# A change to a kernel

A Trainium2 kernel in raw Bass. Each change is traced through the code before it is run; then its result is given, and at the end why.

## The inputs

From the reference program:

~~~python
kernel_name = 'mk_decoder_preln_d2_seqx_r8_8fcdd1'
~~~

The reference program's inputs, by name, type and shape:

~~~text
x: float32 [2, 256, 512]
ctx_4096: float32 [2, 512, 512]
L0_xattn_x1_scale: float32 [1]
L0_xattn_x1_zp: float32 [1]
L0_xattn_x2_scale: float32 [1]
L0_xattn_x2_zp: float32 [1]
L0_ffn_w_gate: float32 [1376, 512]
L0_ffn_w_up: float32 [1376, 512]
L0_ffn_w_down: float32 [512, 1376]
L1_attn_freqs_cos: float32 [1, 64]
L1_attn_freqs_sin: float32 [1, 64]
L1_attn_wq: float32 [4096, 512]
L1_attn_wk: float32 [1024, 512]
L1_attn_wv: float32 [1024, 512]
L1_attn_wo: float32 [512, 4096]
L1_attn_k_cache: float32 [128, 32, 8, 128]
L1_attn_v_cache: float32 [128, 32, 8, 128]
L1_attn_block_idx: int32 [16]
L1_xattn_Wq: float32 [1536, 512]
L1_xattn_Wk: float32 [384, 512]
L1_xattn_Wv: float32 [384, 512]
L1_xattn_Wo: float32 [512, 1536]
L1_ffn_gate_w: float32 [512, 8]
L1_ffn_expert_w: float32 [8, 512, 512]
~~~

## The kernel

This version passes the check below. Parts that the changes do not touch are left out, as marked.

~~~python
from contextlib import ExitStack
import numpy as np
import concourse.bass as bass
from concourse import mybir
F32, BF16, U32, I32 = mybir.dt.float32, mybir.dt.bfloat16, mybir.dt.uint32, mybir.dt.int32
F8, FR = mybir.dt.float8e4, mybir.dt.float32r
ALU, ACT, AX = mybir.AluOpType, mybir.ActivationFunctionType, mybir.AxisListType
P = 128
B, S, D = 2, 256, 512
TOK = B * S
RT = TOK // P
KT = D // P
CTX = 512
TOPK = int(np.log(D))
LAGS = TOPK - 1
HALF = D // 2 + 1
MX = 32
INTER = 1376
IT = -(-INTER // P)
IP = IT * P
ROUND = 1.5 * 2.0 ** 23
EXPONENT = 0x7F800000
TINY = 2.0 ** -100
HD1, NH1, KV1 = 128, 32, 8
BLK, NSEL = 32, 16
HD2, NH2, KV2 = 96, 16, 4
GH = 4
KEYS = 768
KK = KEYS // P
NEXP = 8
UNITS = GH * RT
Q_UNITS = {5: (0, 0, KT), 8: (1, 0, KT), 11: (2, 0, KT), 14: (3, 0, KT // 2), 15: (3, KT // 2, KT)}
V_UNITS = {6: (0, 0, 3), 7: (0, 3, 6), 9: (1, 0, 3), 10: (1, 3, 6), 12: (2, 0, 3), 13: (2, 3, 6)}
NEW_V_UNITS = {0: 2, 1: 3}
Q_OUT = {6: 0, 9: 1, 12: 2}
V_OUT = {8: 0, 11: 1, 14: 2}
def decoder_kernel(nc, x, ctx, ctx_t, qscale, wgu, wd, dft, idft, nyq, freqs, wq1, wk1, wv1, wo1,
                   kcache, vcache, block_idx, wq2, wk2, wv2, wo2, gate_w, expert_w, out):
    es = ExitStack()
    with es:
        def sb(name, shape, dt=F32):
            return es.enter_context(nc.sbuf_tensor(name, shape, dt))
        def sem(name):
            return es.enter_context(nc.semaphore(name))
        X = sb("X", [P, RT, D])
        h_base = nc.sbuf_base
        H = sb("H", [P, RT, D])
        ht_base = nc.sbuf_base
        HT = sb("HT", [P, KT, TOK])
# ... lines 50 to 94 left out
        ARENA = 140480
        base = nc.sbuf_base
        arena = sb("arena", [P, ARENA // 4])
        def parts_at(name, address, n, rows=P):
            return nc.alloc_sbuf_tensor_at(name, [rows, n], FR, offset=address)[:, :].bitcast(F32)
        def at(offset, n, dt=F32):
            size = 2 if dt == BF16 else 1 if dt == F8 else 4
            v = arena[:, offset // 4:offset // 4 + -(-n * size // 4)]
            return v if dt == F32 else v.bitcast(dt)
        def at2(offset, n):
            return arena2[:, offset // 4:offset // 4 + n]
        EKSIZE, EVSIZE = KV2 * B * KEYS, B * KK * KV2 * HD2
        EK0 = at2(0, EKSIZE)[0:HD2].rearrange("p (h b t) -> p h b t", h=KV2, b=B)
        EV0 = at2(EKSIZE * 4, EVSIZE).rearrange("p (b k c) -> p b k c", b=B, k=KK)
        EK = at(0, EKSIZE)[0:HD2].rearrange("p (h b t) -> p h b t", h=KV2, b=B)
        EV = at(EKSIZE * 4, EVSIZE).rearrange("p (b k c) -> p b k c", b=B, k=KK)
        EKH = parts_at("EKH", base2, EKSIZE, HD2).rearrange("p (h b t) -> p h b t", h=KV2, b=B)
        KCH = parts_at("KCH", base2, 4096).rearrange("p (b g t) -> p b g t", b=NSEL, g=KV1)
        KNH = parts_at("KNH", base2 + 16384, 2048).rearrange("p (g t) -> p g t", g=KV1)
        WQH = parts_at("WQH", base2 + 24576, 2048).rearrange("p (j k c) -> p j k c", j=GH, k=KT)
        WOH = parts_at("WOH", base2 + 32768, 2048).rearrange("p (j o) -> p j o", j=GH)
        QTMP = at2(40960, 512)
        dft_sb = at(0, 2048).rearrange("p (k m f) -> p k m f", k=KT, m=KT)
        idft_sb = at(8192, 2 * HALF).rearrange("p (i l) -> p i l", i=2)
        nyq_sb = at(10304, HALF)
        SQ = at(11520, 2048).rearrange("p (m t) -> p m t", m=KT)
        CR = at(19712, 1024).rearrange("p (i l) -> p i l", i=2)
        G = at(23808, LAGS * D).rearrange("p (i f) -> p i f", i=LAGS)
        KC = at(0, 4096).rearrange("p (b g t) -> p b g t", b=NSEL, g=KV1)
        VC = at(16384, 4096).rearrange("p (t c) -> p t c", t=NSEL * BLK // P)
        KN = at(32768, 2048).rearrange("p (g t) -> p g t", g=KV1)
        VN = at(40960, 2048).rearrange("p (t c) -> p t c", t=S // P)
        EXW = at(0, 4096).rearrange("p (s k o) -> p s k o", s=2, k=KT)
        EXWL = parts_at("EXWL", base, 4096).rearrange("p (s k o) -> p s k o", s=2, k=KT)
        EXWH = parts_at("EXWH", base + 16384, 4096).rearrange("p (s k o) -> p s k o", s=2, k=KT)
        PR = at(49152, 4 * KEYS).rearrange("p (i k) -> p i k", i=4)
        PT = at(61440, 2 * KK * TOK).rearrange("p (i k t) -> p i k t", i=2, k=KK)
        WK1 = at(49152, 4096).rearrange("p (k c) -> p k c", k=KT)
        WV1 = [half.rearrange("p (k c) -> p k c", k=KT // 2) for half in (at(73728, 2048), at2(32768, 2048))]
        WK2 = at(49152, KT * KV2 * HD2).rearrange("p (k c) -> p k c", k=KT)
        WV2 = at(73728, KT * KV2 * HD2).rearrange("p (k c) -> p k c", k=KT)
        WN2 = HT[:].rearrange("p k t -> p (k t)")[:, 0:IP]
        blk2 = EV0[:, 0, CTX // P:KK, :].rearrange("p k c -> p (k c)")\
            [:, 0:4 * (IP // MX)].rearrange("p (i b) -> p i b", i=4)
        blkinvs = (blkinv[:], blk2[:, 0], blk2[:, 1])
        blkscales = (blkscale[:], blk2[:, 2], blk2[:, 3])
        WX = at(49152, 2 * IP).rearrange("p (i n) -> p i n", i=2)
        WN = at(60416, IP)
        WM = at(66048, IP)
        WQ8 = at(71680, 2 * IP, BF16).rearrange("p (i n) -> p i n", i=2)
        CTXT = at(77312, 2048).rearrange("p (k t) -> p k t", k=KT)
        CQ = at(86016, 4096, BF16).rearrange("p (b k f) -> p b k f", b=B, k=KT)
        EWK = at(94208, KT * KV2 * HD2).rearrange("p (k c) -> p k c", k=KT)
        EWV = at(100352, KT * KV2 * HD2).rearrange("p (k c) -> p k c", k=KT)
        CN = at(34048, 1024).rearrange("p (k f) -> p k f", k=2)
        HQT = at(34048, 2048, BF16).rearrange("p (k t) -> p k t", k=KT)
        CSD = at(38144, 1024).rearrange("p (b f) -> p b f", b=B)
        SG = at(38144, IP)
        I8 = at(43776, IP, F8)
        IQ = at(45184, IP, BF16)
        HQ = at(94208, 2048, BF16).rearrange("p (r f) -> p r f", r=RT)
        IQT = at(98304, IP, BF16).rearrange("p (k t) -> p k t", k=IT)
        H8 = at(101120, D, F8)
        WGU = at(106688, KT * 2 * IP, BF16).rearrange("p (k c) -> p k c", k=KT)
        WD = at(106688 + KT * 2 * IP * 2, IT * D, BF16).rearrange("p (k o) -> p k o", k=IT)
        WQ = at(86016, 2048).rearrange("p (j k c) -> p j k c", j=GH, k=KT)
        WO = at(94208, 2048).rearrange("p (j o) -> p j o", j=GH)
        QTH = parts_at("QTH", base + 102400, 2048).rearrange("p (j t) -> p j t", j=GH)
        OTH = parts_at("OTH", base + 110592, 2048).rearrange("p (j t) -> p j t", j=GH)
        VS = at(118784, B * KK * HD2)
        HTH = parts_at("HTH", base + 123392, 2048).rearrange("p (k t) -> p k t", k=KT)
        QT = at(131584, 2048).rearrange("p (j t) -> p j t", j=GH)
        KCL = parts_at("KCL", base, 4096).rearrange("p (b g t) -> p b g t", b=NSEL, g=KV1)
        KNL = parts_at("KNL", base + 32768, 2048).rearrange("p (g t) -> p g t", g=KV1)
        EKL = parts_at("EKL", base, EKSIZE, HD2).rearrange("p (h b t) -> p h b t", h=KV2, b=B)
        WQL = parts_at("WQL", base + 86016, 2048).rearrange("p (j k c) -> p j k c", j=GH, k=KT)
        WOL = parts_at("WOL", base + 94208, 2048).rearrange("p (j o) -> p j o", j=GH)
        QTL = parts_at("QTL", base + 131584, 2048).rearrange("p (j t) -> p j t", j=GH)
        HTL = parts_at("HTL", h_base, 2048).rearrange("p (k t) -> p k t", k=KT)
        OTL = parts_at("OTL", ht_base, 2048).rearrange("p (j t) -> p j t", j=GH)
        VS1 = VS[:, 0:KK * HD1].rearrange("p (k c) -> p k c", k=KK)
        VS2 = VS.rearrange("p (b k c) -> p b k c", b=B, k=KK)
        PS = es.enter_context(nc.psum_tensor("PS", [P, 8, 512], F32))
        def bank(n):
            return PS[:, n, :]
        def bankb(n):
            return PS[:, n, :].bitcast(BF16)
        SC = [PS[:, 0:2, :].rearrange("p a n -> p (a n)"), PS[:, 2:4, :].rearrange("p a n -> p (a n)")]
        B_PT, B_OT, B_MISC = (4, 5), 6, 7
        V_BANKS = (6, 7, 6, 7)
        LAST_BANKS = (7, 0, 1, 2)
        names = """x_in qs_in dft_in freqs_in gw_in bidx_in ctxn_in ctxt_in ew_in wx_in0 wx_in1 kc_in vc_in
            scales_ready wn_ready wq_rounded
            ek_in ev_in spilled kch_ready kcl_ready w_hi w_ready ht_hi ht_lo q_raw q_hi ot_hi exw_hi exw_ready
            wkv_in wo_in exw_in0 exw_in1 h2_out out_done
            consts ident rowbase_done iota_done pool_chain dve_chain
            ln_stats ln_centred ln_squared_d ln_squared_p ln_var ln_rstd h_ready ht_psum ht_act ht_dve
            dft_psum sq_ready power_ready corr_psum tap_diff tap_exp off_ready tap_added
            qs_ready cn_used cq_ready csum_psum csum_used q1_ready at_psum at_ready b_psum b_used
            wx_used wq8_ready wt_psum wt_ev ectx_psum ectx_ev
            hq_ready hqt_psum hqt_ready gu_psum tanh_ready up_used sg_free iq_ready iqt_psum iqt_ready
            down_psum down_used
            q_psum q_cos q_ready vn_psum vn_ev vs_ready
            sc_ready nmax_ready exp_done rsum_ready pn_ready pt_psum pt_ev_a pt_ev_d ot_psum ot_ev
            y_psum y_added
            lg_psum lg_diff lg_exp me_psum me_added""".split()
        s = {n: sem(n) for n in names}
        wq_in = [sem(f"wq_in{j}") for j in range(GH)]
        tap_in = [sem(f"tap_in{j}") for j in range(LAGS)]
        h2 = nc.dram_tensor("h2", (TOK, 2 * D), F32, kind="Internal").ap()
        ek_dram = nc.dram_tensor("ek_dram", (HD2, KV2 * B, CTX), F32, kind="Internal").ap()
        ev_dram = nc.dram_tensor("ev_dram", (P, B, CTX // P * KV2 * HD2), F32, kind="Internal").ap()
        h2_flat = h2.rearrange("a (b o) -> (a b) o", o=1)
        NCH = IT
        CHUNKS = [2 * D] * NCH + [IP] * (D // P)
        SHARED = 4
        CONTEXT_AT = {0: (0, 1), 1: (2, 3), 2: (4, 5), 3: (6, 7), 5: (8, 9), 6: (10, 11), 7: (12, 13), 8: (14, 15)}
        KPAIRS = KV1 // 2
        def q_weights(G, j):
            if isinstance(G, int) and G in (0, KV1):
                return 2 * GH * G + j + 1
            return 2 * GH * G - GH + j + 1
        def o_weights(g, last):
            return 2 * GH * g + (2 if last else 3) * GH
        WQ_SPLIT = {0: 0, 3: 1, 6: 2, 9: 3}
        WO_SPLIT = {10: 0, 11: 1, 12: 2, 13: 3}
        def fr(ap):
            return ap.bitcast(FR)
        def blocks(ap, n):
            return ap.rearrange("p (b e) -> p b e", e=MX)
        def spread(ap, nb):
            return ap[:, 0:nb].unsqueeze(2).broadcast_to([P, nb, MX])
        block = es.enter_context(nc.Block())
        @block.sync
        def _(sp):
            sp.dma_start(X[:], x.rearrange("(r p) f -> p r f", p=P)).then_inc(s["x_in"], 16)
            sp.dma_start(qs[:], qscale.partition_broadcast(P)).then_inc(s["qs_in"], 16)
            sp.dma_start(dft_sb, dft).then_inc(s["dft_in"], 16)
            def load_chunk(c):
                if c >= 2 + SHARED:
                    sp.wait_ge(s["wn_ready"], c - 1 - SHARED)
                elif c >= 2:
                    sp.wait_ge(s["wx_used"], c - 1)
                dst = WX[:, c % 2, 0:CHUNKS[c]]
                if c < NCH:
                    src = wgu[c * 2 * P:(c + 1) * 2 * P, :].rearrange("(t p) f -> p t f", p=P)
                    dst = dst.rearrange("p (t f) -> p t f", t=2)
                else:
                    src = wd[(c - NCH) * P:(c - NCH + 1) * P, :]
                sp.dma_start(dst, src).then_inc(s[f"wx_in{c % 2}"], 16)
            load_chunk(0)
            load_chunk(1)
            sp.dma_start(CN, ctx[0, 0:2 * P, :].rearrange("(k p) f -> p k f", p=P)).then_inc(s["ctxn_in"], 16)
            sp.dma_start(CTXT, ctx_t[0].rearrange("(k p) t -> p k t", p=P)).then_inc(s["ctxt_in"], 16)
            sp.dma_start(EWK, wk2).then_inc(s["ew_in"], 16)
            sp.dma_start(EWV, wv2).then_inc(s["ew_in"], 16)
            sp.dma_start(idft_sb, idft).then_inc(s["dft_in"], 16)
            sp.dma_start(nyq_sb[0:1, :], nyq).then_inc(s["dft_in"], 16)
            sp.dma_start(cs[:], freqs).then_inc(s["freqs_in"], 16)
            sp.dma_start(gw[:], gate_w).then_inc(s["gw_in"], 16)
            sp.dma_start(bidx[:], block_idx).then_inc(s["bidx_in"], 16)
            sp.wait_ge(s["h_ready"], RT)
            for c in range(2):
                sp.dma_start(h2[:, c * D:(c + 1) * D].rearrange("(r p) f -> p r f", p=P), H[:])\
                  .then_inc(s["h2_out"], 16)
            for n in range(1, 4):
                load_chunk(n + 1)
                sp.wait_ge(s["cn_used"], n)
                sp.dma_start(CN, ctx[n // 2, (n % 2) * 2 * P:(n % 2 + 1) * 2 * P, :]
                             .rearrange("(k p) f -> p k f", p=P)).then_inc(s["ctxn_in"], 16)
            load_chunk(5)
            sp.wait_ge(s["ectx_psum"], 8)
            sp.dma_start(CTXT, ctx_t[1].rearrange("(k p) t -> p k t", p=P)).then_inc(s["ctxt_in"], 16)
            for c in range(6, len(CHUNKS)):
                load_chunk(c)
            sp.wait_ge(s["ectx_ev"], 16)
            sp.dma_start(ek_dram, EK0[:, :, :, 0:CTX].rearrange("p h b t -> p (h b) t")).then_inc(s["spilled"], 16)
            sp.dma_start(ev_dram, EV0[:, :, 0:CTX // P, :].rearrange("p b k c -> p b (k c)")).then_inc(s["spilled"], 16)
            sp.wait_ge(s["bidx_in"], 16)
            sp.wait_ge(s["tap_added"], RT * (LAGS + 1))
            for q in range(P // BLK):
                with sp.Fori(0, NSEL * BLK // P) as t:
                    blk = sp.value_load(bidx[0:1, bass.ds(t * (P // BLK) + q, 1)], min_val=0, max_val=127)
                    sp.dma_start(KC[:, bass.ds(t * (P // BLK) + q, 1), :, :].rearrange("p a g t -> p (a g t)"),
                                 kcache[bass.ds(blk, 1)].rearrange("a p c -> p (a c)")).then_inc(s["kc_in"], 16)
                    sp.dma_start(VC[BLK * q:BLK * (q + 1), bass.ds(t, 1), :].rearrange("p a c -> p (a c)"),
                                 vcache[bass.ds(blk, 1)].rearrange("a p c -> p (a c)")).then_inc(s["vc_in"], 16)
            sp.wait_ge(s["wt_psum"], NCH + 2 * (D // P))
            sp.wait_ge(s["ectx_psum"], 16)
            sp.dma_start(WK1, wk1).then_inc(s["wkv_in"], 16)
            sp.wait_ge(s["spilled"], 32)
            for i in range(2):
                sp.dma_start(WV1[i], wv1[:, i * (KT // 2):(i + 1) * (KT // 2), :]).then_inc(s["wkv_in"], 16)
            def load_wq(w, j, group):
                sp.dma_start(WQ[:, j, :, 0:w.shape[4]],
                             w[bass.ds(group, 1), j]
                             .rearrange("a p k c -> p (a k) c")).then_inc(wq_in[j], 16)
            def load_wo(w, group):
                sp.dma_start(WO[0:w.shape[1]],
                             w[bass.ds(group, 1)].rearrange("a p j o -> p (a j) o")).then_inc(s["wo_in"], 16)
            def attention_loads(wq, wo, groups, g0):
                load_wo(wo, 0)
                for j in range(GH):
                    sp.wait_ge(s["q_psum"], KPAIRS + GH * g0 + j + 1)
                    load_wq(wq, j, 1)
                with sp.Fori(0, groups - 2) as g:
                    for j in range(GH):
                        sp.wait_ge(s["q_psum"], KPAIRS + GH * g0 + GH * (g + 1) + j + 1)
                        load_wq(wq, j, g + 2)
                    sp.wait_ge(s["y_psum"], RT * g0 + RT * (g + 1))
                    load_wo(wo, g + 1)
                sp.wait_ge(s["y_psum"], RT * (g0 + groups - 1))
                load_wo(wo, groups - 1)
            sp.wait_ge(s["b_psum"], RT)
            for j in range(GH):
                load_wq(wq1, j, 0)
            sp.wait_ge(s["down_used"], RT)
            attention_loads(wq1, wo1, KV1, 0)
# ... lines 313 to 337 left out
        def _(pool):
# ... lines 339 to 350 left out
            def layer_norm(stage):
                if stage < 3:
                    for r in range(2, RT):
                        pool.wait_ge(s["ln_centred"], RT * stage + 2 * r - 3)
                        pool.tensor_tensor(H[:, r, :], H[:, r, :], H[:, r, :], ALU.mult).then_inc(s["ln_squared_p"], 1)
                pool.wait_ge(s["ln_var"], stage + 1)
                pool.tensor_tensor(rstd[:], var_eps[:], minus_half[:], ALU.pow).then_inc(s["ln_rstd"], 1)
# ... lines 358 to 370 left out
            def gather(r, k):
                if r:
                    pool.wait_ge(s["tap_added"], (LAGS + 1) * (r - 1) + k + 2)
                pool.indirect_dma_start(G[:, k, :], None, h2_flat,
                                        bass.IndirectOffsetOnAxis(ap=tapoff[:, r, k:k + 1], axis=0))\
                    .then_inc(tap_in[k], 16)
            def normalised(c):
                n, nb = CHUNKS[c], CHUNKS[c] // MX
                pool.wait_ge(s["scales_ready"], c - SHARED + 1)
                pool.tensor_tensor(blocks((WN, WN2)[c % 2][:, 0:n], n), blocks(WX[:, c % 2, 0:n], n),
                                   spread(blkinvs[c % 3], nb), ALU.mult).then_inc(s["wn_ready"], 1)
            def scaled(c):
                n, nb = CHUNKS[c], CHUNKS[c] // MX
                q = WQ8[:, c % 2, 0:n]
                pool.wait_ge(s["wq_rounded"], c - SHARED + 1)
                pool.tensor_tensor(blocks(q, n), blocks(q, n), spread(blkscales[c % 3], nb), ALU.mult)\
                    .then_inc(s["wq8_ready"], 1)
            for k in range(LAGS):
                gather(0, k)
            normalised(SHARED)
            for c in range(SHARED, len(CHUNKS)):
                if c + 1 < len(CHUNKS):
                    normalised(c + 1)
# ... lines 394 to 397 left out
            def weight_lo(n, lo, raw, hi):
                pool.wait_ge(s["w_hi"], n)
                pool.tensor_tensor(fr(lo), raw, hi, ALU.subtract).then_inc(s["w_ready"], 1)
# ... lines 401 to 434 left out
            def values1(g, half):
                o, v = ((VS1[:, 0:4, :], VC), (VS1[:, 4:6, :], VN))[half]
                pool.tensor_copy(o, v[:, :, bass.ds(g * HD1, HD1)]).then_inc(s["vs_ready"], 1)
            def values2(g, b):
                pool.tensor_copy(VS2[:, b], EV[:, b, :, bass.ds(g * HD2, HD2)]).then_inc(s["vs_ready"], 1)
# ... lines 440 to 449 left out
        def _(act):
            def transposed(i):
                for k in (0, 2):
                    act.wait_ge(s["ht_psum"], KT * i + k + 1)
                    act.activation(HT[:, k, :], bank(k), ACT.Copy).then_inc(s["ht_act"], 1)
                if i:
                    for k in range(KT):
                        act.wait_ge(s["ht_act"], 2 * i + k // 2 + 1)
                        if k % 2:
                            act.wait_ge(s["ht_dve"], 2 * i + k // 2 + 1)
                        act.activation(fr(HTH[:, k, :]), HT[:, k, :], ACT.Copy).then_inc(s["ht_hi"], 1)
            def weight_hi(raw, hi):
                act.activation(fr(hi), raw, ACT.Copy).then_inc(s["w_hi"], 1)
            def context_step(n):
                act.wait_ge(s["ectx_psum"], n + 1)
                b, m = divmod(n, 8)
                if m < 4:
                    o, i = EK0[:, m, b, 0:CTX], bank(6 + n % 2)[0:HD2, :]
                else:
                    o, i = EV0[:, b, m - 4, :], bank(6 + n % 2)[:, 0:KV2 * HD2]
                act.activation(o, i, ACT.Copy).then_inc(s["ectx_ev"], 1)
            def weight_step(w):
                act.wait_ge(s["wt_psum"], w + 1)
                if w < NCH:
                    act.activation(WGU[:, :, w * 2 * P:(w + 1) * 2 * P],
                                   bankb(4 + w % 2).rearrange("p (k c) -> p k c", k=KT), ACT.Copy)\
                       .then_inc(s["wt_ev"], 1)
                else:
                    d, part = divmod(w - NCH, 2)
                    k0, k1 = (0, 8) if part == 0 else (8, IT)
                    act.activation(WD[:, k0:k1, d * P:(d + 1) * P],
                                   bankb(4 + w % 2)[:, 0:(k1 - k0) * P].rearrange("p (k c) -> p k c", c=P),
                                   ACT.Copy).then_inc(s["wt_ev"], 1)
# ... lines 483 to 493 left out
            def quantised_out(r, bk, psum, ready):
                act.wait_ge(s[psum], r + 1)
                act.activation(HQT[:, :, r * P:(r + 1) * P], bankb(bk)[:, 0:D].rearrange("p (k c) -> p k c", k=KT),
                               ACT.Copy).then_inc(s[ready], 1)
# ... lines 498 to 500 left out
            def gate_tanh(r):
                act.wait_ge(s["gu_psum"], r + 1)
                if r:
                    act.wait_ge(s["sg_free"], r)
                act.activation(SG, PS[:, 0:3, :].rearrange("p a n -> p (a n)")[:, 0:IP], ACT.Tanh, scale=0.5)\
                   .then_inc(s["tanh_ready"], 1)
            def inner_transposed(r):
                for part, (k0, k1) in enumerate(((0, 8), (8, IT))):
                    act.wait_ge(s["iqt_psum"], 2 * r + part + 1)
                    act.activation(IQT[:, k0:k1, :],
                                   bankb(6)[:, 0:(k1 - k0) * P].rearrange("p (k c) -> p k c", c=P),
                                   ACT.Copy).then_inc(s["iqt_ready"], 1)
# ... lines 513 to 525 left out
            def rope_cos(n, table):
                act.wait_ge(s["q_psum"], n + 1)
                act.wait_ge(s["q_ready"], n)
                act.activation(QTMP, bank(B_MISC), ACT.Copy, scale=table[:, 0:1]).then_inc(s["q_cos"], 1)
            def attention(first, groups, rotated, hd, new_values_out):
                def queries_out(G, j):
                    n = KPAIRS + GH * G + j
                    if rotated:
                        rope_cos(n, rope_q)
                    else:
                        act.wait_ge(s["q_psum"], n + 1)
                        act.activation(QT[0:hd, j, :], bank(B_MISC)[0:hd, :], ACT.Copy,
                                       scale=float(hd) ** -0.5).then_inc(s["q_raw"], 1)
                def head_out(G, j):
                    act.wait_ge(s["ot_psum"], GH * G + j + 1)
                    act.activation(fr(OTH[0:hd, j, :]), bank(B_OT)[0:hd, :], ACT.Copy).then_inc(s["ot_hi"], 1)
                def exps(U, slot, pair):
                    act.wait_ge(s["nmax_ready"], U + 1)
                    act.activation(PR[:, slot, :], SC[pair][:, 0:KEYS], ACT.Exp, bias=nmax[:, slot:slot + 1],
                                   accum_out=psum_exp[:, slot:slot + 1]).then_inc(s["exp_done"], 1)
                def group(g, tail, last):
                    for u in range(UNITS):
                        U = UNITS * g + u
# ... lines 549 to 588 left out
            def new_values_out1(n):
                act.wait_ge(s["vn_psum"], n + 1)
                act.activation(VN[:, n // 2, (n % 2) * 512:(n % 2 + 1) * 512], bank(V_BANKS[n]), ACT.Copy)\
                   .then_inc(s["vn_ev"], 1)
# ... lines 593 to 609 left out
            def new_values_out2(r):
                act.wait_ge(s["vn_psum"], 8 + r + 1)
                act.activation(EV[:, r // 2, 4 + r % 2, :], bank(V_BANKS[r])[:, 0:KV2 * HD2], ACT.Copy)\
                   .then_inc(s["vn_ev"], 1)
# ... lines 614 to 620 left out
            def expert_hi(i, e):
                act.wait_ge(s[f"exw_in{e}"], 16 * (i + 1))
                act.activation(fr(EXWH[:, e]), EXW[:, e], ACT.Copy).then_inc(s["exw_hi"], 1)
# ... lines 624 to 627 left out
        def _(dve):
            chain = [0]
            def step(ins):
                chain[0] += 1
                ins.then_inc(s["dve_chain"], 1)
                dve.wait_ge(s["dve_chain"], chain[0])
            def layer_norm(stage):
                if stage < 3:
                    def summed(out):
                        step(dve.tensor_reduce(parts2[:], parts[:].rearrange("p r (b e) -> p r b e", e=8),
                                               AX.X, ALU.add))
                        step(dve.tensor_reduce(out, parts2[:], AX.X, ALU.add))
# ... lines 640 to 672 left out
            def transposed(i):
                for k in (1, 3):
                    dve.wait_ge(s["ht_psum"], KT * i + k + 1)
                    dve.tensor_copy(HT[:, k, :], bank(k)).then_inc(s["ht_dve"], 1)
                if i:
                    for k in range(KT):
                        dve.wait_ge(s["ht_hi"], KT * (i - 1) + k + 1)
                        dve.tensor_tensor(fr(HTL[:, k, :]), HT[:, k, :], HTH[:, k, :], ALU.subtract)\
                           .then_inc(s["ht_lo"], 1)
            def block_scale(src, n, up, down, blkinv=blkinv, blkscale=blkscale, last=None):
                nb = n // MX
                step(dve.tensor_reduce(blkamax[:, 0:nb], blocks(src, n), AX.X, ALU.max, apply_absolute_value=True))
                a = blkamax[:, 0:nb].bitcast(U32)
                step(dve.tensor_scalar(a, a, EXPONENT, None, ALU.bitwise_and))
                step(dve.tensor_scalar(blkscale[:, 0:nb], blkamax[:, 0:nb], TINY, down, ALU.max, ALU.mult))
                if last:
                    dve.reciprocal(blkinv[:, 0:nb], blkscale[:, 0:nb]).then_inc(last, 1)
                    return
                step(dve.reciprocal(blkinv[:, 0:nb], blkscale[:, 0:nb]))
                if up != 1.0:
                    step(dve.tensor_scalar(blkinv[:, 0:nb], blkinv[:, 0:nb], up, None, ALU.mult))
            def weight_chunk(c):
                n = CHUNKS[c]
                nb = n // MX
                w, nn, mm, q = WX[:, c % 2, 0:n], WN[:, 0:n], WM[:, 0:n], WQ8[:, c % 2, 0:n]
                dve.wait_ge(s[f"wx_in{c % 2}"], 16 * (c // 2 + 1))
                block_scale(w, n, 1.0, 0.25)
                chain[0] += 1
                dve.tensor_tensor(blocks(nn, n), blocks(w, n), spread(blkinv, nb), ALU.mult)\
                   .then_inc(s["dve_chain"], 1)
                dve.wait_ge(s["dve_chain"], chain[0])
                step(dve.tensor_scalar(mm.bitcast(U32), nn.bitcast(U32), EXPONENT, None, ALU.bitwise_and))
                dve.sem_inc(s["wx_used"], 1)
                step(dve.tensor_scalar(mm, mm, 1.0, ROUND / 2, ALU.max, ALU.mult))
                step(dve.tensor_tensor(nn, nn, mm, ALU.add))
                if c >= 2:
                    dve.wait_ge(s["wt_psum"], c - 1 if c - 2 < NCH else NCH + 2 * (c - 2 - NCH) + 2)
                step(dve.tensor_tensor(q, nn, mm, ALU.subtract))
                step(dve.tensor_scalar(q, q, 6.0, -6.0, ALU.min, ALU.max))
                dve.tensor_tensor(blocks(q, n), blocks(q, n), spread(blkscale, nb), ALU.mult)\
                   .then_inc(s["wq8_ready"], 1)
            def chunk_scales(c):
                dve.wait_ge(s[f"wx_in{c % 2}"], 16 * (c // 2 + 1))
                if c >= SHARED + 3:
                    dve.wait_ge(s["wq8_ready"], c - 2)
                block_scale(WX[:, c % 2, 0:CHUNKS[c]], CHUNKS[c], 1.0, 0.25, blkinvs[c % 3], blkscales[c % 3],
                            s["scales_ready"])
            def chunk_rounded(c):
                n = CHUNKS[c]
                nn, mm, q = (WN, WN2)[c % 2][:, 0:n], WM[:, 0:n], WQ8[:, c % 2, 0:n]
                dve.wait_ge(s["wn_ready"], c - SHARED + 1)
                step(dve.tensor_scalar(mm.bitcast(U32), nn.bitcast(U32), EXPONENT, None, ALU.bitwise_and))
                step(dve.tensor_scalar(mm, mm, 1.0, ROUND / 2, ALU.max, ALU.mult))
                step(dve.tensor_tensor(nn, nn, mm, ALU.add))
                dve.wait_ge(s["wt_psum"], c - 1 if c - 2 < NCH else NCH + 2 * (c - 2 - NCH) + 2)
                step(dve.tensor_tensor(q, nn, mm, ALU.subtract))
                dve.tensor_scalar(q, q, 6.0, -6.0, ALU.min, ALU.max).then_inc(s["wq_rounded"], 1)
            def act_quant(dst, src, n, q8):
                nb = n // MX
                block_scale(src, n, 1.0, 16.0)
                step(dve.tensor_tensor(blocks(src, n), blocks(src, n), spread(blkinv, nb), ALU.mult))
                step(dve.tensor_scalar(q8, src, 7.5 / 64, -7.5 / 64, ALU.min, ALU.max, saturate=False))
                return dve.tensor_tensor(blocks(dst, n), blocks(q8, n), spread(blkscale, nb), ALU.mult)
            dve.wait_ge(s["x_in"], 16)
            layer_norm(0)
            dve.wait_ge(s["qs_in"], 16)
            dve.reciprocal(inv_s[:], qs[:].rearrange("p (i c) -> p c i", c=2)[:, 0, :]).then_inc(s["qs_ready"], 1)
            step(dve.tensor_tensor(s12[:], qs[:, 0:1], qs[:, 2:3], ALU.mult))
            step(dve.tensor_scalar(dz[:], qs[:].rearrange("p (i c) -> p c i", c=2)[:, 1, :], -1.0, 128.0,
                                   ALU.mult, ALU.add))
            step(dve.tensor_scalar(dzs[:], dz[:], s12[:, 0:1], None, ALU.mult))
            step(dve.tensor_scalar(dconst[:], dzs[:, 0:1], dz[:, 1:2], float(D), ALU.mult, ALU.mult))
            transposed(0)
            dve.wait_ge(s["freqs_in"], 16)
            dve.tensor_copy(rope_k[:, 0:1], cs[:, 0:1])
            dve.tensor_copy(rope_k[0:64, 1:2], cs[0:64, 1:2])
            step(dve.tensor_scalar(rope_k[64:128, 1:2], cs[64:128, 1:2], -1.0, None, ALU.mult))
            step(dve.tensor_scalar(rope_q[:], rope_k[:], float(HD1) ** -0.5, None, ALU.mult))
            dve.wait_ge(s["iota_done"], 1)
            step(dve.tensor_copy(iota8[:], iota8i[:]))
            weight_chunk(0)
            weight_chunk(1)
            dve.wait_ge(s["sq_ready"], KT)
            for i in range(2):
                dve.tensor_tensor(SQ[:, i, :], SQ[:, i, :], SQ[:, i + 2, :], ALU.add).then_inc(s["power_ready"], 1)
            weight_chunk(2)
            for r in range(RT):
                dve.wait_ge(s["corr_psum"], r + 1)
                c = CR[:, r % 2, :]
                dve.tensor_copy(c[:, 1:HALF], bank(r)[:, 1:HALF])
                dve.tensor_copy(c[:, HALF:D], bank(r)[:, HALF - 2:0:-1])
                dve.tensor_copy(tapv[:, r, LAGS:TOPK], bank(r)[:, 0:1])
                step(dve.memset(c[:, 0:1], -3.0e38))
                step(dve.max(top8[:, r, :], c))
                step(dve.max_index(top_at[:, r, :], top8[:, r, :], c))
                step(dve.tensor_copy(tapv[:, r, 0:LAGS], top8[:, r, 0:LAGS]))
            dve.wait_ge(s["rowbase_done"], 1)
            step(dve.tensor_scalar(rowbase[:], rowbase[:], 2.0 * D, None, ALU.mult))
            dve.tensor_tensor(tapoff[:], top_at[:, :, 0:LAGS],
                              rowbase[:].unsqueeze(2).broadcast_to([P, RT, LAGS]), ALU.add)\
               .then_inc(s["off_ready"], 1)
            step(dve.tensor_reduce(tapm[:], tapv[:], AX.X, ALU.max))
            dve.tensor_tensor(tapv[:], tapv[:], tapm[:].unsqueeze(2).broadcast_to([P, RT, TOPK]), ALU.subtract)\
               .then_inc(s["tap_diff"], 1)
            weight_chunk(3)
            dve.wait_ge(s["tap_exp"], 1)
            step(dve.tensor_reduce(tapm[:], tapw[:], AX.X, ALU.add))
            step(dve.reciprocal(tapm[:], tapm[:]))
            step(dve.tensor_tensor(tapw[:], tapw[:], tapm[:].unsqueeze(2).broadcast_to([P, RT, TOPK]), ALU.mult))
            chunk_scales(SHARED)
            for c in range(SHARED, len(CHUNKS)):
                if c + 1 < len(CHUNKS):
                    chunk_scales(c + 1)
                chunk_rounded(c)
            n = 0
            for r in range(RT):
                for k in range(-1, LAGS):
                    if k >= 0:
                        dve.wait_ge(tap_in[k], 16 * (r + 1))
                    src = H[:, r, :] if k < 0 else G[:, k, :]
                    w = tapw[:, r, TOPK - 1:TOPK] if k < 0 else tapw[:, r, k:k + 1]
                    dve.scalar_tensor_tensor(X[:, r, :], src, w, X[:, r, :], ALU.mult, ALU.add)\
                       .then_inc(s["tap_added"], 1)
                    n += 1
                    dve.wait_ge(s["tap_added"], n)
            layer_norm(1)
            for b in range(B):
                dve.wait_ge(s["csum_psum"], b + 1)
                dve.tensor_scalar(CSD[:, b, :], bank(4 + b), dzs[:, 0:1], None, ALU.mult).then_inc(s["csum_used"], 1)
            dve.wait_ge(s["h_ready"], 2 * RT)
            for r in range(RT):
                h = H[:, r, :]
                step(dve.tensor_scalar(h, h, inv_s[:, 0:1], qs[:, 1:2], ALU.mult, ALU.add))
                step(dve.tensor_scalar(h, h, 0.0, 255.0, ALU.max, ALU.min))
                dve.tensor_scalar(HQ[:, r, :], h, ROUND, -(ROUND + 128.0), ALU.add, ALU.add)\
                   .then_inc(s["q1_ready"], 1)
            for r in range(RT):
                dve.wait_ge(s["q1_ready"], r + 1)
                ins = dve.tensor_reduce(rowsum[:, r:r + 1], HQ[:, r, :], AX.X, ALU.add)
            step(ins)
            step(dve.tensor_scalar(rowsum[:], rowsum[:], dzs[:, 1:2], dconst[:, 0:1], ALU.mult, ALU.add))
            for r in range(RT):
                dve.wait_ge(s["b_psum"], r + 1)
                step(dve.scalar_tensor_tensor(H[:, r, :], bank(4 + r), s12[:, 0:1], CSD[:, r // 2, :],
                                              ALU.mult, ALU.add))
                dve.scalar_tensor_tensor(X[:, r, :], H[:, r, :], rowsum[:, r:r + 1], X[:, r, :],
                                         ALU.add, ALU.add).then_inc(s["b_used"], 1)
            dve.wait_ge(s["b_used"], RT)
            layer_norm(2)
            dve.wait_ge(s["h_ready"], 3 * RT)
            for r in range(RT):
                act_quant(HQ[:, r, :], H[:, r, :], D, H8).then_inc(s["hq_ready"], 1)
                dve.wait_ge(s["hq_ready"], r + 1)
            def down_added(r):
                dve.wait_ge(s["down_psum"], r + 1)
                dve.tensor_tensor(X[:, r, :], X[:, r, :], bank(7), ALU.add).then_inc(s["down_used"], 1)
                dve.wait_ge(s["down_used"], r + 1)
                dve.bn_stats(stats[:, r, :], X[:, r, :]).then_inc(s["ln_stats"], 1)
            for r in range(RT):
                dve.wait_ge(s["tanh_ready"], r + 1)
                step(dve.scalar_tensor_tensor(SG, SG, 1.0, PS[:, 0:3, :].rearrange("p a n -> p (a n)")[:, 0:IP],
                                              ALU.add, ALU.mult))
                dve.scalar_tensor_tensor(SG, SG, 0.5, PS[:, 3:6, :].rearrange("p a n -> p (a n)")[:, 0:IP],
                                         ALU.mult, ALU.mult).then_inc(s["up_used"], 1)
                dve.wait_ge(s["up_used"], r + 1)
                if r:
                    dve.wait_ge(s["iqt_psum"], 2 * r)
                act_quant(IQ, SG, IP, I8).then_inc(s["iq_ready"], 1)
                dve.sem_inc(s["sg_free"], 1)
                if r:
                    down_added(r - 1)
            down_added(RT - 1)
            dve.wait_ge(s["down_used"], RT)
            def rotate(n, bk, dst, table):
                dve.wait_ge(s["q_cos"], n + 1)
                dve.scalar_tensor_tensor(dst[0:64, :], bank(bk)[64:128, :], table[64:128, 1:2], QTMP[0:64, :],
                                         ALU.mult, ALU.add)
                dve.scalar_tensor_tensor(dst[64:128, :], bank(bk)[0:64, :], table[0:64, 1:2], QTMP[64:128, :],
                                         ALU.mult, ALU.add).then_inc(s["q_raw"], 1)
            def split_rows(n, lo, raw, hi):
                dve.wait_ge(s["q_raw"], n + 1)
                dve.tensor_copy(fr(hi), raw).then_inc(s["q_hi"], 1)
                dve.wait_ge(s["q_hi"], n + 1)
                dve.tensor_tensor(fr(lo), raw, hi, ALU.subtract).then_inc(s["q_ready"], 1)
            def attention(first, groups, rotated, hd, last_queries):
                def row_max(U, slot, pair):
                    dve.wait_ge(s["sc_ready"], U + 1)
                    dve.tensor_reduce(nmax[:, slot:slot + 1], SC[pair][:, 0:KEYS], AX.X, ALU.max, negate=True)\
                       .then_inc(s["nmax_ready"], 1)
                def row_sum(U, slot):
                    dve.wait_ge(s["exp_done"], U + 1)
                    dve.reciprocal(rsum[:, slot:slot + 1], psum_exp[:, slot:slot + 1]).then_inc(s["rsum_ready"], 1)
                def queries_out(G, j):
                    if rotated:
                        n = KPAIRS + GH * G + j
                        rotate(n, B_MISC, QT[:, j, :], rope_q)
                def queries_split(G, j):
                    split_rows(KPAIRS + GH * G + j, QTL[0:hd, j, :], QT[0:hd, j, :], QTH[0:hd, j, :])
                def head_out(G, j):
                    dve.wait_ge(s["ot_hi"], GH * G + j + 1)
                    dve.tensor_tensor(fr(OTL[0:hd, j, :]), bank(B_OT)[0:hd, :], OTH[0:hd, j, :], ALU.subtract)\
                       .then_inc(s["ot_ev"], 1)
                def output_added(G, r, bk):
                    dve.wait_ge(s["y_psum"], RT * G + r + 1)
                    dve.tensor_tensor(X[:, r, :], X[:, r, :], bank(bk), ALU.add).then_inc(s["y_added"], 1)
                    if r == RT - 1:
                        dve.wait_ge(s["y_added"], RT * (G + 1))
                def group(g, tail, last):
                    for u in range(UNITS):
                        U = UNITS * g + u
                        dve.wait_ge(s["pt_psum"], 2 * U + 1)
                        dve.tensor_copy(PT[:, (u // 4) % 2, 0:3, u % 4 * P:(u % 4 + 1) * P],
# ... lines 885 to 918 left out
            def first_rows(n):
                if n < KPAIRS:
                    dst, hi, lo = (k[:, 2 * n:2 * n + 2, :].rearrange("p g t -> p (g t)") for k in (KN, KNH, KNL))
                else:
                    dst, hi, lo = (q[:, n - KPAIRS, :] for q in (QT, QTH, QTL))
                if n == 0:
                    dve.wait_ge(s["spilled"], 32)
                rotate(n, 4 + n % 4, dst, rope_k if n < KPAIRS else rope_q)
                split_rows(n, lo, dst, hi)
# ... lines 928 to 941 left out
            def first_queries(j):
                split_rows(KPAIRS + NH1 + j, QTL[0:HD2, j, :], QT[0:HD2, j, :], QTH[0:HD2, j, :])
# ... lines 944 to 948 left out
            def expert_lo(n, e):
                dve.wait_ge(s["exw_hi"], n + 1)
                dve.tensor_tensor(fr(EXWL[:, e]), EXW[:, e], EXWH[:, e], ALU.subtract).then_inc(s["exw_ready"], 1)
# ... lines 952 to 974 left out
            def two_experts(i, last):
                for e in range(2):
                    for r in range(RT):
                        dve.wait_ge(s["me_psum"], RT * (2 * i + e) + r + 1)
                        dve.scalar_tensor_tensor(X[:, r, :], bank(4 * e + r), wexp[:, r, bass.ds(2 * i + e, 1)],
                                                 X[:, r, :], ALU.mult, ALU.add).then_inc(s["me_added"], 1)
                    dve.wait_ge(s["me_added"], RT * (2 * i + e + 1))
                    if not last:
                        expert_lo(2 * i + e + 2, e)
# ... lines 984 to 988 left out
        def _(pe):
            def transposed(i):
                for r in range(RT):
                    pe.wait_ge(s["h_ready"], RT * (i and i + 2) + r + 1)
                    for k in range(KT):
                        mm = pe.transpose(bank(k)[:, r * P:(r + 1) * P], H[:, r, k * P:(k + 1) * P], identf[:])
                        if r == RT - 1:
                            mm.then_inc(s["ht_psum"], 1)
            def ht_ready(i):
                pe.wait_ge(s["ht_act"], 2 * (i + 1))
                pe.wait_ge(s["ht_dve"], 2 * (i + 1))
# ... lines 1000 to 1057 left out
            def quantised_transposed(r, bk):
                for k in range(KT):
                    mm = pe.transpose(bankb(bk)[:, k * P:(k + 1) * P], HQ[:, r, k * P:(k + 1) * P], identb[:])
                return mm
# ... lines 1062 to 1071 left out
            def ffn_input(r):
                pe.wait_ge(s["hq_ready"], r + 1)
                if r >= 2:
                    pe.wait_ge(s["hqt_ready"], r - 1)
                quantised_transposed(r, 6 + r % 2).then_inc(s["hqt_psum"], 1)
            ffn_input(0)
            WIDTHS = [(0, 512), (512, 1024), (1024, IP)]
            def gate_up(r):
                pe.wait_ge(s["hqt_ready"], r + 1)
                if r:
                    pe.wait_ge(s["tanh_ready"], r)
                    pe.wait_ge(s["up_used"], r)
                for half in range(2):
                    for w, (c0, c1) in enumerate(WIDTHS):
                        for k in range(KT):
                            mm = pe.matmul(bank(3 * half + w)[:, 0:c1 - c0], HQT[:, k, r * P:(r + 1) * P],
                                           WGU[:, k, half * IP + c0:half * IP + c1], start=k == 0, stop=k == KT - 1)
                mm.then_inc(s["gu_psum"], 1)
# ... lines 1090 to 1113 left out
            def product(out, xh, xl, yh, yl, start, stop):
                pe.matmul(out, fr(xh), fr(yh), start=start, stop=False)
                pe.matmul(out, fr(xh), fr(yl), start=False, stop=False)
                return pe.matmul(out, fr(xl), fr(yh), start=False, stop=stop)
            def project_q(j, G, bk, hd, k0=0, k1=KT):
                pe.wait_ge(s["w_ready"], q_weights(G, j))
                for k in range(k0, k1):
                    mm = product(bank(bk)[0:hd, :], WQH[:, j, k, 0:hd], WQL[:, j, k, 0:hd], HTH[:, k, :], HTL[:, k, :],
                                 k == 0, k == KT - 1)
                if k1 == KT:
                    mm.then_inc(s["q_psum"], 1)
            def attention(first, groups, hd, keys, new_values):
                def scores(g, U, u, pair):
                    j, r = divmod(u, RT)
                    rows = slice(r * P, (r + 1) * P)
                    for part, (c0, c1) in enumerate(((0, 512), (512, KEYS))):
                        mm = product(SC[pair][:, c0:c1], QTH[0:hd, j, rows], QTL[0:hd, j, rows],
                                     *keys(g, r // 2, part), True, True)
                    mm.then_inc(s["sc_ready"], 1)
# ... lines 1133 to 1150 left out
                def project_out(g, r, bk, last=False):
                    if r == 0:
                        pe.wait_ge(s["w_ready"], o_weights(g, last))
                        pe.wait_ge(s["ot_ev"], GH * (g + 1))
                    rows = slice(r * P, (r + 1) * P)
                    for j in range(GH):
                        mm = product(bank(bk), OTH[0:hd, j, rows], OTL[0:hd, j, rows], WOH[0:hd, j, :], WOL[0:hd, j, :],
                                     j == 0, j == GH - 1)
                    mm.then_inc(s["y_psum"], 1)
                def group(g, tail, last):
                    for u in range(UNITS):
                        U = UNITS * g + u
# ... lines 1163 to 1231 left out
            def new_values1(n, bk):
                for k in range(KT):
                    mm = pe.matmul(bank(bk), HT[:, k, (n // 2) * P:(n // 2 + 1) * P],
                                   WV1[k // 2][:, k % 2, (n % 2) * 512:(n % 2 + 1) * 512], start=k == 0, stop=k == KT - 1)
                mm.then_inc(s["vn_psum"], 1)
            def new_values2(r, bk):
                for k in range(KT):
                    mm = pe.matmul(bank(bk)[:, 0:KV2 * HD2], HT[:, k, r * P:(r + 1) * P], WV2[:, k, :],
                                   start=k == 0, stop=k == KT - 1)
                mm.then_inc(s["vn_psum"], 1)
            pe.wait_ge(s["q_ready"], KPAIRS + 1)
            pe.wait_ge(s["kcl_ready"], 4)
            def keys1(g, b, part):
                gs = bass.ds(g, 1)
                if part == 0:
                    return [k[:, :, gs, :].rearrange("p b a t -> p b (a t)") for k in (KCH, KCL)]
                return [k[:, gs, :].rearrange("p a t -> p (a t)") for k in (KNH, KNL)]
            def keys2(g, b, part):
                c0, c1 = ((0, 512), (512, KEYS))[part]
                return [k[:, bass.ds(g - KV1, 1), b, c0:c1].rearrange("p a t -> p (a t)") for k in (EKH, EKL)]
# ... lines 1252 to 1277 left out
            def two_experts(i, banks_used):
                for e in range(2):
                    pe.wait_ge(s["exw_ready"], 2 * i + e + 1)
                    for r in range(RT):
                        if banks_used:
                            pe.wait_ge(s["me_added"], RT * (2 * i - 2 + e) + r + 1)
                        for k in range(KT):
                            rows = slice(r * P, (r + 1) * P)
                            mm = product(bank(4 * e + r), HTH[:, k, rows], HTL[:, k, rows], EXWH[:, e, k, :],
                                         EXWL[:, e, k, :], k == 0, k == KT - 1)
                        mm.then_inc(s["me_psum"], 1)
# ... lines 1289 to 1304 left out
def kernel(**inputs):
# ... lines 1306 to 1310 left out
    def tiled(w):
        return w.reshape(-1, P, w.shape[1]).transpose(1, 0, 2)
    def halves(w):
        return _np.concatenate([w[..., 0::2], w[..., 1::2]], -1)
    def per_head(w, hd):
        w = w.reshape(-1, GH, hd, KT, P).transpose(0, 1, 4, 3, 2)
        return w
    def padded(w, rows, cols):
        z = _np.zeros((rows, cols), w.dtype)
        z[:w.shape[0], :w.shape[1]] = w
        return z
    fwd, inv, nyq = tables()
    ctx = a["ctx_4096"]
    data = {
# ... lines 1325 to 1331 left out
        "freqs": _np.stack([_np.tile(a["L1_attn_freqs_cos"][0], 2), _np.tile(a["L1_attn_freqs_sin"][0], 2)], 1),
# ... lines 1333 to 1348 left out
    for name, v in data.items():
        v = _np.ascontiguousarray(v)
        arrays[f"in_{name}"] = v
        args.append(nc.dram_tensor(f"in_{name}", v.shape, _mybir.dt.from_np(v.dtype), kind="ExternalInput").ap())
    args.append(nc.dram_tensor("out_0", (TOK, D), _mybir.dt.float32, kind="ExternalOutput").ap())
# ... lines 1354 to 1357 left out
~~~

## The check

Each version is built for the chip and then run in the instruction-level simulator with its race detector on. The run must end, and the outputs must be finite and agree with the reference within bounds. A version can fail by a data race, a semaphore race, a deadlock, NaN or inf, wrong values, a read of memory that it has not written, or a refusal by the build. The simulator fills memory that was never written with NaN and refuses most reads of bytes that still belong to an earlier tile.

## Change 1, to the kernel above

~~~diff
--- before.py
+++ after.py
@@ -207,7 +207,7 @@
         h2_flat = h2.rearrange("a (b o) -> (a b) o", o=1)
         NCH = IT
         CHUNKS = [2 * D] * NCH + [IP] * (D // P)
-        SHARED = 4
+        SHARED = 5
         CONTEXT_AT = {0: (0, 1), 1: (2, 3), 2: (4, 5), 3: (6, 7), 5: (8, 9), 6: (10, 11), 7: (12, 13), 8: (14, 15)}
         KPAIRS = KV1 // 2
         def q_weights(G, j):
@@ -779,6 +779,8 @@
             step(dve.tensor_reduce(tapm[:], tapw[:], AX.X, ALU.add))
             step(dve.reciprocal(tapm[:], tapm[:]))
             step(dve.tensor_tensor(tapw[:], tapw[:], tapm[:].unsqueeze(2).broadcast_to([P, RT, TOPK]), ALU.mult))
+            for c in range(4, SHARED):
+                weight_chunk(c)
             chunk_scales(SHARED)
             for c in range(SHARED, len(CHUNKS)):
                 if c + 1 < len(CHUNKS):
~~~

### Trace

1. Hunk 1: `SHARED = 4` becomes 5. It feeds `load_chunk` (`wn_ready`, `wx_used`), Pool's `normalised` and `scaled`, DVE's `chunk_scales` and `chunk_rounded`, and both chunk loops. Hunk 2: DVE runs `weight_chunk(4)` before `chunk_scales(SHARED)`. It touches `WX` slot 0, `WN`, `WM`, `WQ8` slot 0, `blkamax`, `blkinv`, `blkscale`, `wx_in0`, `wx_used`, `wt_psum`, `wq8_ready` and `dve_chain`.

2. Constants: IT = 11, IP = 1408, `CHUNKS` is 11 of 1024 and 4 of 1408, indices 0 to 14. DVE alone makes chunks 0 to 4; Pool and DVE share 5 to 14.

3. Does `load_chunk` still protect the `WX` slot? Chunk 6 now takes the second arm, `sp.wait_ge(s["wx_used"], c - 1)` = 5. `wx_used` receives one increment per `weight_chunk`, so the fifth belongs to chunk 4, the last holder of slot 0. The `dve.sem_inc` follows a `dve_chain` wait on the `tensor_tensor` that reads `w`, so the reads are complete. Chunk 7 waits `wn_ready` >= 1, the normalising of chunk 5; chunk 10 waits 4, chunk 8; chunk 14 waits 8, chunk 12. Each is the chunk two back, and its scale read precedes `scales_ready`, which precedes `wn_ready`. Closed.

4. Are the `wx_in` counts met? `weight_chunk(4)` waits `wx_in0` >= 48, the third load of that slot. Chunk 6's DMA is issued only after `wx_used` 5, behind that wait, so its increments cannot fill the 48. `chunk_scales(5)` waits `wx_in1` >= 48, and chunk 7's load lies behind `wn_ready` 1. Closed.

5. Does the rotation of three scale sets survive a start at 5? Sets: 5 uses 2, 6 uses 0, 7 uses 1, 8 uses 2. The guard `if c >= SHARED + 3` starts at 8 and waits `wq8_ready` >= 6: five from DVE plus `scaled(5)`. That is the previous holder of set 2. Chunk 14 waits 12, `scaled(11)`, again set 2. Chunk 7 needs no guard, being the first user of set 1. Chunk 6 takes set 0, last read by `weight_chunk(4)`'s final multiply on DVE itself. That multiply has no wait directly behind it, but the strict FIFO queue the Trainium skill's TensorE page gives for VectorE, plus the drain between operations and several chained steps of `chunk_scales(5)`, come before the overwrite. It is a write after a read on one engine, behind the waits of those chained steps.

6. Can the normalised buffers collide? Chunk 5 is odd, so Pool begins with `WN2`, which is `HT`. The DFT's use of `HT` is past: DVE waited `sq_ready` >= KT before `scales_ready`, and chunk 5 already used `WN2` in the old order. Chunk 6 writes `WN`, read by `weight_chunk(4)`; those reads are chained before `chunk_scales(6)` gives `scales_ready` 2, which `normalised(6)` awaits. `normalised(7)` reuses `WN2`; whether `scaled(5)` precedes it rests on lines 394 to 397, left out; the printed definitions order the call by `wq_rounded` 1 if so, and this does not depend on the value of `SHARED`.

7. `WQ8` slots: `weight_chunk(4)` waits `wt_psum` >= 3, chunk 2 transposed, before writing slot 0. `chunk_rounded(5)` waits 4, chunk 3 in slot 1; `chunk_rounded(6)` waits 5, chunk 4 in slot 0; `chunk_rounded(14)` waits 11 + 2 + 2 = 15, both parts of chunk 12. Closed by those waits.

8. Is `wq8_ready` raced by two incrementers? The fifth increment now comes from DVE. Pool's sixth waits `wq_rounded` >= 1, issued by DVE in `chunk_rounded(5)`, well after `weight_chunk(4)` on the same FIFO engine and behind chained steps. Values 5 and 6 arrive in order.

9. Can it deadlock? `chunk_scales(6)` needs load 6, which needs `wx_used` 5 and, earlier on SP, `ectx_psum` >= 8. `CONTEXT_AT` places context steps 0 to 7 at 0 to 3, so they need at most chunks already quantised by DVE; the PE loop itself is left out. `weight_chunk(4)` needs load 4 and `wt_psum` 3, both formerly required of chunk 4 at this place too. Pool's `wn_ready` no longer gates load 6. No new cycle appears.

10. Values: `block_scale` with (1.0, 0.25), the exponent mask, the rounding, the clamp and the final scale are the same in `weight_chunk` as in the shared path. nb = 32, and operands match chunks 0 to 3, so nothing new is asked of the build. No new name is read before its write.

11. Weighing: every count follows `SHARED` consistently. The riskiest new access is chunk 6's DMA into `WX` slot 0, closed by `wx_used` >= 5 after the chained multiply. The forecast is a pass, with residual doubt only from the left-out PE and Pool lines.

Verdict before the run: it passes the check (chance of passing: 93 in 100).

### Result

The version passed the check.

## Why change 1 passed

A near version deadlocked:

~~~text
DeadlockException: Deadlock detected!
simulate(): machine quiescent with 36 timeline(s) still parked — deadlock:
  core 0 I-104: parked on SemWait { wait: SyncWait { sync_type: semaphore, id: 170, ant_name: Some("wx_used"), wait_mode: sem_ge_imm, wait_value: Some(5), wait_reg: None }, receive_overhead_ns: 0 }
  core 0 I-1196: parked on SemWait { wait: SyncWait { sync_type: semaphore, id: 172, ant_name: Some("wt_psum"), wait_mode: sem_ge_imm, wait_value: Some(5), wait_reg: None }, receive_overhead_ns: 8 }
[cut]
~~~

From that version to this one:

~~~diff
--- before.py
+++ after.py
@@ -780,4 +780,6 @@
             step(dve.reciprocal(tapm[:], tapm[:]))
             step(dve.tensor_tensor(tapw[:], tapw[:], tapm[:].unsqueeze(2).broadcast_to([P, RT, TOPK]), ALU.mult))
+            for c in range(4, SHARED):
+                weight_chunk(c)
             chunk_scales(SHARED)
             for c in range(SHARED, len(CHUNKS)):
~~~

Raising `SHARED` to 5 moves two boundaries together: `load_chunk(6)` now waits `wx_used` >= `c - 1` = 5, and the shared loop starts at chunk 5. Only `weight_chunk` increments `wx_used`, once per call, and the other printed calls cover chunks 0 to 3. So the place most easily broken is chunk 4: someone must quantise it. The added `for c in range(4, SHARED): weight_chunk(c)` does, giving the fifth `wx_used` and the fifth `wq8_ready`.

The near version lacks exactly those two lines. Its message shows I-104 parked on `wx_used` 5, which fits `load_chunk(6)` on SP. I-1196, parked on `wt_psum` 5, is likely ScalarE's `weight_step(4)`, which waits `w + 1`: chunk 4 never reached the transposes. DVE's own `chunk_rounded(6)` also waits 5, but `chunk_scales(6)` comes first and needs `wx_in0` 64, while chunks 0, 2 and 4 give 48.

The rest follows `SHARED`. Chunk 7 waits `wn_ready` 1, chunk 5's normalising; `chunk_scales(8)` waits `wq8_ready` 6, after `scaled(5)`. The deciding rule, that each wait needs enough increments, comes from the code and the message.

On a chip. No chip run of this version is shown, and a pass in the simulator leaves that open.

The trace in hindsight. The forecast was right. Step 3 decided it: "the fifth belongs to chunk 4", with steps 4 and 9 following load 6. Step 9 rested on left-out PE lines for the context steps, and step 6 left the reuse of `WN2` to left-out Pool lines. Printed lines close the latter: `normalised(7)` waits `scales_ready` 3, from `chunk_scales(7)`, which DVE issues after `chunk_rounded(5)` has waited on its last read of `WN2`. The pass settles the doubt over a deadlock in the simulator.

To carry over. When a constant moves the boundary between two producers of one chunk sequence, check that every index still has a producer, and recount each semaphore's increments against the waits that the constant shifts.
